# A change to a kernel

A Trainium2 kernel in raw Bass. Each change is traced through the code before it is run; then its result is given, and at the end why.

## The inputs

From the reference program:

~~~python
kernel_name = 'mk_xattn_ffn_d1_seqx_r4_4fec20'
~~~

The reference program's inputs, by name, type and shape:

~~~text
x: float32 [2, 1024, 256]
ctx_1024: float32 [2, 64, 256]
mask_BxS2_bk0: bool [2, 64]
L0_xattn_ln_x_w: float32 [256]
L0_xattn_ln_x_b: float32 [256]
L0_xattn_ln_l_w: float32 [256]
L0_xattn_ln_l_b: float32 [256]
L0_xattn_Wq: float32 [256, 512]
L0_xattn_Wkv: float32 [256, 1024]
L0_xattn_q_scale: float32 [64]
L0_xattn_k_scale: float32 [64]
L0_xattn_Wo: float32 [512, 256]
L0_xattn_ln_o_w: float32 [256]
L0_xattn_ln_o_b: float32 [256]
L0_ffn_router_w: float32 [256, 16]
L0_ffn_expert_bias: float32 [16]
L0_ffn_shared_w1: float32 [1, 256, 1024]
L0_ffn_shared_w2: float32 [1, 256, 1024]
L0_ffn_shared_w3: float32 [1, 1024, 256]
L0_ffn_routed_w1: float32 [16, 256, 256]
L0_ffn_routed_w2: float32 [16, 256, 256]
L0_ffn_routed_w3: float32 [16, 256, 256]
~~~

## The kernel

This version passes the check below. Parts that the changes do not touch are left out, as marked.

~~~python
from contextlib import ExitStack
import concourse.bass as bass
from concourse import mybir
F32 = mybir.dt.float32
F32R = mybir.dt.float32r
I32 = mybir.dt.int32
ACT = mybir.ActivationFunctionType
ALU = mybir.AluOpType
AX = mybir.AxisListType
B, S, D = 2, 1024, 256
M = 64
H, DH = 8, 64
INNER = H * DH
P = 128
DK = D // P
TQ = S // P
TK = TQ + 1
NT = B * TQ
BH = B * H
QC = 512
CH = S // QC
SCALE = 8.0
LN_EPS, L2_EPS = 1e-5, 1e-12
MASKED = -1e30
E, HID = 16, 256
SH = 1024
SU = SH // P
GR = 512
RCOL = 32
RT = P // RCOL
RR = TQ // RT
NG = NT * P // GR
TOP = 2
NS = (TOP * NT * P + E * (P - 1)) // P
NGAT = 3
FAR = 99.0
PAIRS = B * H // 2
NCH = PAIRS * CH
BATCH = 3
PHASES = TK // BATCH
RING = 3
# ... lines 42 to 48 stand in the diff
    eng.wait_ge(sem, value)
def build(nc, x, ctx, mask, ln_x_w, ln_x_b, ln_l_w, ln_l_b, wq, wkv, q_scale, k_scale, wo,
          ln_o_w, ln_o_b, router_w, expert_bias, sw1, sw2, sw3, rw1, rw2, rw3, out, dbg=None):
    es = ExitStack()
    def sb(name, shape, dt=F32, stack=es):
        return stack.enter_context(nc.sbuf_tensor(name, shape, dt))
    def sem(name):
# ... lines 56 to 61 stand in the diff
    zero = sb("zero", [P, 1])
    zrow = sb("zrow", [P, D])
    lnw = sb("lnw", [P, 2, 2, DK])
    qks = sb("qks", [P, 2])
    maskf = sb("maskf", [P, B])
    mask_i = sb("mask_i", [M, B], I32)
    maskrow_i = sb("maskrow_i", [P, B, M], I32)
    wr = sb("wr", [P, DK, RCOL])
    ebias = sb("ebias", [P, E])
    exps = sb("exps", [P, NS + 1], I32)
    posi = sb("posi", [P, NT, TOP], I32)
    gate = sb("gate", [P, NT, TOP])
    st = sb("st", [P, 2, 6])
    mv = sb("mv", [P, 2, 2])
    sd = sb("sd", [P, 2, 1])
    rs = sb("rs", [P, 2, 1])
    first = ExitStack()
    wqkv = sb("wqkv", [P, DK, 3 * INNER], stack=first)
    xin = sb("xin", [P, 2, D], stack=first)
    xn = sb("xn", [P, 2, D], stack=first)
    xn2 = sb("xn2", [P, 2, D], stack=first)
    xT = sb("xT", [P, 2, DK, P], stack=first)
    sq = sb("sq", [P, 2, INNER], stack=first)
    ssq = sb("ssq", [P, 2 * H], stack=first)
    nrm = sb("nrm", [P, 2 * H], stack=first)
    rnr = sb("rnr", [P, 2 * H], stack=first)
    first_end = nc.sbuf_bytes_remaining
    first.close()
# ... lines 90 to 95 left out
    gat = [sb(f"slot_result{i}", [P, TOP, D], stack=moe) for i in range(NGAT)]
    moe.close()
    early = ExitStack()
    prob = sb("prob", [P, PROBS, 2, QC], stack=early)
    early.enter_context(nc.sbuf_tensor("rest_of_first", [P, (nc.sbuf_bytes_remaining - first_end) // 4], F32))
    att = ExitStack()
    on = sb("on", [P, TQ, B, INNER], stack=att)
    kn = sb("kn", [P, TK, B, INNER], stack=att)
    vn = sb("vn", [P, TK, B, INNER], stack=att)
    k_hi, k_lo, q_hi, q_lo = [], [], [], []
    for i in range(2):
        k_hi.append(sb(f"k_hi{i}", [P, TK * P], F32R, att))
        k_lo.append(sb(f"k_lo{i}", [P, TK * P], F32R, att))
        q_hi.append(sb(f"q_hi{i}", [P, S], F32R, att))
        q_lo.append(sb(f"q_lo{i}", [P, S], F32R, att))
# ... lines 111 to 122 stand in the diff
    att_end = nc.sbuf_bytes_remaining
    att.close()
    ffn = ExitStack()
    w3r = sb("w3r", [P, E, HID // P, D], stack=ffn)
    x2 = sb("x2", [P, NT, D], stack=ffn)
    xf = sb("xf", [P, NT, D], stack=ffn)
    xfT = sb("xfT", [P, DK, NT * P], stack=ffn)
    w12r = sb("w12r", [P, E, DK, 2 * HID], stack=ffn)
# ... lines 131 to 137 stand in the diff
    W12_AT = 4 * (B * H * TQ * DH + 3 * NT * D)
    CST_AT = 4 * (TQ + 2 * TK) * B * INNER
    rt.enter_context(nc.sbuf_tensor("below_consts", [P, CST_AT // 4], F32))
    below_bytes = nc.sbuf_bytes_remaining
    wo_sb = sb("wo_sb", [P, INNER // P, D], stack=rt)
    lno = sb("lno", [P, 2, D], stack=rt)
    xres = sb("xres", [P, 2, 2, D], stack=rt)
    yn = sb("yn", [P, 2, D], stack=rt)
    cst_bytes = below_bytes - nc.sbuf_bytes_remaining
    onehot = [sb(f"onehot{k}", [P, NT, E], stack=rt) for k in range(TOP)]
    logits = sb("logits", [P, RR, B * P], stack=rt)
    score = sb("score", [P, NT, E], stack=rt)
    sel = sb("sel", [P, NT, E], stack=rt)
    work = [sb(f"work{k}", [P, NT, E], stack=rt) for k in range(2)]
    best = sb("best", [P, NT], stack=rt)
# ... lines 153 to 166 left out
    rt_bytes = below_bytes - nc.sbuf_bytes_remaining
    PER_E = 4 * DK * 2 * HID
    OVER_C = (CST_AT - W12_AT) // PER_E
    OVER_R = (CST_AT + cst_bytes - W12_AT) // PER_E
    OVER_END = -(-(CST_AT + rt_bytes - W12_AT) // PER_E)
    rt.close()
    early.close()
    bank = [es.enter_context(nc.psum_tensor(f"bank{i}", [P, 512], F32)) for i in range(8)]
    ident_made, ln_loaded, w_loaded = sem("ident_made"), sem("ln_weights_loaded"), sem("projections_loaded")
    consts_loaded, consts_made, masks_made = sem("consts_loaded"), sem("consts_made"), sem("masks_made")
    xs_zeroed = sem("xs_zeroed")
    x_loaded, x_used, var_ready, rs_ready = sem("x_loaded"), sem("x_used"), sem("var_ready"), sem("rs_ready")
    xnorm_ready, xt_turned, xT_ready = sem("xnorm_ready"), sem("xt_turned"), sem("xT_ready")
    q_made, k_made, v_made = sem("q_made"), sem("k_made"), sem("v_made")
    sq_ready, ssq_ready, nrm_ready = sem("sq_ready"), sem("ssq_ready"), sem("nrm_ready")
    q_used, k_used, v_used = sem("q_used"), sem("k_used"), sem("v_used")
    ring_made, ring_used, hi_ready = sem("ring_made"), sem("ring_used"), sem("hi_ready")
# ... lines 184 to 189 stand in the diff
    xf_ready, xf_turned, xf_moved = sem("xf_ready"), sem("xf_turned"), sem("xf_moved")
    logits_made, logits_ready, logits_turned = sem("logits_made"), sem("logits_ready"), sem("logits_turned")
    d_consts, score_ready, taken_ready, counts_made, routed = (sem("d_consts"), sem("score_ready"),
                                                              sem("taken_ready"), sem("counts_made"), sem("routed"))
    placed, gates_ready, scattered = sem("placed"), sem("gates_ready"), sem("scattered")
    w12s_loaded, w3s_loaded, wr_loaded = sem("w12s_loaded"), sem("w3s_loaded"), sem("routed_weights_loaded")
    hid_made, sil_ready, hid_ready, ysh_made, ysh_added = (sem("hid_made"), sem("sil_ready"), sem("hid_ready"),
                                                         sem("ysh_made"), sem("ysh_added"))
    slot_loaded = [sem(f"slot_loaded{i}") for i in range(4)]
    slot_turned, slotT_ready, w_placed, rh_made = (sem("slot_turned"), sem("slotT_ready"), sem("w_placed"),
                                                   sem("rh_made"))
    rsil_ready, rg_ready, ry_made, yo_ready = sem("rsil_ready"), sem("rg_ready"), sem("ry_made"), sem("yo_ready")
    yo_stored = [sem(f"yo_stored{i}") for i in range(2)]
    gathered = [sem(f"gathered{i}") for i in range(NGAT)]
    combined, out_stored = sem("combined"), sem("out_stored")
# ... lines 205 to 222 left out
    TURN_AT = {0: (0, 1), 1: (2, 3, 4)}
    K_LEFT, K_RIGHT, Q_LEFT, Q_RIGHT, K_CTX = range(TURNS)
    ring_at, ring_order = {}, []
    def ring_put(*key):
        ring_at[key] = len(ring_order)
        ring_order.append(key)
    def ring_rounds(i, numbers):
        for r in numbers:
            if r is not None:
                ring_put("piece", i, r, 0)
                ring_put("piece", i, r, 1)
    for g in range(TURNS):
        ring_put("turn", 0, g)
    ring_rounds(0, range(NROUND))
    for i in range(PAIRS):
        ring_put("neg", i)
        for f in range(CH * PHASES):
            if i + 1 < PAIRS:
                for g in TURN_AT.get(f, ()):
                    ring_put("turn", i + 1, g)
                ring_rounds(i + 1, ROUNDS.get(f, ()))
            if f == PHASES:
                ring_put("sum", 2 * i)
# ... lines 246 to 251 stand in the diff
    LOW, HIGH = slice(0, DH), slice(DH, P)
    GB = NG - 1
    FIRST = 2
    EARLY = FIRST
    COUNT_AT = 15
    def beside(n):
        t = FIRST + n // 2
        return t if n >= 0 and n % 2 == 0 and t < TQ else None
    def cbanks(t, late=False):
        i = 4 if t == 0 else 2 if t == EARLY and not late else 6
        return bank[i], bank[i + 1]
    block = es.enter_context(nc.Block())
    @block.sync
    def _(sp):
        c = consts_loaded
        def load_x(t, kind):
            wait(sp, x_used, t)
            for b in range(B):
                if kind == "latent":
# ... lines 271 to 277 left out
            sp.dma_start(wqkv[:, k, INNER:], wkv[k * P:(k + 1) * P, :]).then_inc(w_loaded, 16)
        for r in range(2):
            sp.dma_start(qks[r * DH:(r + 1) * DH, 0:1], q_scale.rearrange("(p a) -> p a", a=1)).then_inc(c, 16)
            sp.dma_start(qks[r * DH:(r + 1) * DH, 1:2], k_scale.rearrange("(p a) -> p a", a=1)).then_inc(c, 16)
        for b in range(B):
            sp.dma_start(mask_i[:, b:b + 1], mask[b, :].rearrange("(m a) -> m a", a=1)).then_inc(c, 16)
        for r in (0, DH):
            sp.dma_start(maskrow_i[r:r + 1, :, :], mask.rearrange("(a b) m -> a b m", a=1)).then_inc(c, 16)
        sp.dma_start(ebias[:, :], expert_bias.rearrange("(a d) -> a d", a=1).to_broadcast([P, E])).then_inc(c, 16)
        sp.dma_start(wr[:, :, 0:E], router_w.rearrange("(k p) e -> p k e", p=P)).then_inc(c, 16)
        with sp.Fori(1, TQ) as t:
            load_x(t, "latent")
        load_x(TQ, "context")
        sp.wait_ge(masks_made, 1)
        for s in range(NS):
# ... lines 293 to 298 stand in the diff
        sp.dma_start(lno[:, 1, :], ln_o_b.rearrange("(a d) -> a d", a=1).to_broadcast([P, D])).then_inc(c_loaded, 16)
        def load_res(t):
            wait(sp, xres_used, t - 1)
            for b in range(B):
# ... lines 303 to 308 stand in the diff
            load_res(t)
        def load_w12(e):
            sp.dma_start(w12r[:, e, :, 0:HID], rw1[e].rearrange("(k p) h -> p k h", p=P)).then_inc(wr_loaded, 16)
            sp.dma_start(w12r[:, e, :, HID:], rw2[e].rearrange("(k p) h -> p k h", p=P)).then_inc(wr_loaded, 16)
        with sp.Fori(0, OVER_C) as e:
            load_w12(e)
        with sp.Fori(OVER_END, E) as e:
            load_w12(e)
        sp.wait_ge(y_made, TQ)
        with sp.Fori(0, E) as e:
            sp.dma_start(w3r[:, e, :, :], rw3[e].rearrange("(k p) d -> p k d", p=P)).then_inc(wr_loaded, 16)
        sp.wait_ge(xf_ready, TQ)
        for e in range(OVER_C, OVER_R):
            load_w12(e)
        sp.wait_ge(gates_ready, 1)
# ... lines 324 to 326 left out
        def slot(s, i, c):
            if inside(s + 3):
                wait(sp, slot_turned, s)
# ... lines 330 to 345 left out
    def _(pool):
        g = nc.gpsimd
        g.memset(half[:, :, :], -0.5)
        g.memset(eps[:, :, :], LN_EPS)
        g.memset(ident[:, :], 0.0)
        g.memset(wr[:, :, E:], 0.0)
        g.drain()
        g.affine_select(out=ident[:, :], in_=ident[:, :], compare_op=ALU.not_equal, fill=1.0,
                        base=0, pattern=[[-1, P]], channel_multiplier=1)
        g.drain().then_inc(ident_made, 1)
        def deviations(made, count, ready):
            pool.wait_ge(made, count)
            g.tensor_tensor(sd[:, :, :], mv[:, :, 1:2], eps[:, :, :], ALU.add)
            g.drain()
            g.tensor_tensor(rs[:, :, :], sd[:, :, :], half[:, :, :], ALU.pow).then_inc(ready, 1)
# ... lines 361 to 367 stand in the diff
        g.memset(maskrow[:, :, :].bitcast(F32), 0.0)
        g.drain()
        def stage_a(t):
            deviations(var_ready, 2 * t + 3, rs_ready)
            if not (isinstance(t, int) and t == TQ - 1):
                deviations(var_ready, 2 * t + 4, rs_ready)
        stage_a(0)
        pool.wait_ge(consts_loaded, 16 * NC_CONST)
        g.tensor_scalar(maskf[0:M, :], mask_i[:, :], -1.0, -MASKED, ALU.add, ALU.mult)
        for r in (0, DH):
            g.drain()
            g.tensor_scalar(maskrow[r:r + 1, :, :], maskrow_i[r:r + 1, :, :], -1.0, -MASKED, ALU.add, ALU.mult)
            g.drain()
            g.memset(firstrow[r:r + 1, :].bitcast(F32), 1.0)
            g.drain()
        g.tensor_scalar(qks[:, 0:1], qks[:, 0:1], SCALE, None, ALU.mult)
        for r in (0, DH):
            g.affine_select(out=own_tile[:, :], in_=own_tile[:, :], compare_op=ALU.not_equal, fill=1.0,
                            base=-r, pattern=[[-1, TQ]], channel_multiplier=1)
            g.drain()
        g.drain().then_inc(masks_made, 1)
        with pool.Fori(1, TQ - 1) as t:
            stage_a(t)
# ... lines 391 to 397 stand in the diff
            for kt in range(2, ADDS):
                pool.wait_ge(probs_ready, 2 * (n + kt + 1))
                pool.wait_ge(summed, ADDS * m + kt - 1)
                g.tensor_tensor(acc[:, m % 2, :, :], acc[:, m % 2, :, :], prob[:, (n + kt) % PROBS, :, :],
                                ALU.add).then_inc(summed, 1)
            pool.wait_ge(tail_ready, m + 1)
            pool.wait_ge(summed, ADDS * (m + 1) - 1)
            g.tensor_tensor(acc[:, m % 2, :, :], acc[:, m % 2, :, :], tail[:, :, :], ALU.add).then_inc(summed, 1)
        pool.wait_ge(o_ready, NCH)
        g.memset(upper[:, :], 1.0)
        g.memset(allones[:, :], 1.0)
        g.iota(number_i[:, :], pattern=[[1, E]], base=-int(FAR), channel_multiplier=0)
        g.iota(slot_i[:, :], pattern=[[1, NS + 1]], base=0, channel_multiplier=0)
        g.drain()
        g.tensor_copy(number[:, :], number_i[:, :])
# ... lines 413 to 417 left out
        def add_bias(t):
            pool.wait_ge(xres_loaded[t % 2], 32 * (t // 2 + 1))
            g.tensor_tensor(xres[:, t % 2, :, :], xres[:, t % 2, :, :], lno[:, 1, :].unsqueeze(1).to_broadcast([P, 2, D]),
                            ALU.add).then_inc(xres_ready, 1)
# ... lines 422 to 436 left out
        for n in range(NT):
            wait(pool, combined, n - NGAT + 1)
# ... lines 439 to 443 left out
    def _(pe):
        mm_ = nc.tensor.matmul
        pe.wait_ge(ident_made, 1)
        def turn_x(t):
            pe.wait_ge(xnorm_ready, t + 1)
            for c in range(B):
                for k in range(DK):
                    last = nc.tensor.transpose(bank[c][:, k * P:(k + 1) * P], xn2[:, c, k * P:(k + 1) * P], ident[:, :])
                last.then_inc(xt_turned, 1)
        def project(n, c, j):
            made, used = ((q_made, q_used), (k_made, k_used), (v_made, v_used))[j]
            pe.wait_ge(xT_ready, n + 1)
            wait(pe, used, n - 1)
            for k in range(DK):
                last = mm_(bank[2 + 3 * c + j][:, :], xT[:, c, k, :], wqkv[:, k, j * INNER:(j + 1) * INNER],
# ... lines 459 to 461 left out
        def stage_a(t):
            for j in range(3):
                project(2 * t, 0, j)
            for j in range(2):
                project(2 * t + 1, 1, j)
            turn_x(t + 1)
            project(2 * t + 1, 1, 2)
        pe.wait_ge(w_loaded, 16 * 2 * DK)
        pair_loop(pe, stage_a, TQ)
        for c in range(B):
            for j in (1, 2):
                project(NT + c, c, j)
        pe.wait_ge(q_used, NT)
        pe.wait_ge(k_used, NT + B)
        pe.wait_ge(v_used, NT + B)
# ... lines 477 to 483 stand in the diff
            cols = slice(j * P, (j + 1) * P)
            src, first, n = {K_LEFT: (kn, 0, 4), K_RIGHT: (kn, 4, 4), K_CTX: (kn, TQ, 1),
                             Q_LEFT: (on, 0, 4), Q_RIGHT: (on, 4, 4)}[g]
            dst = ring_slot("turn", i, g)
            for a in range(n):
                last = nc.tensor.transpose(dst[:, a * P:(a + 1) * P], src[:, first + a, b, cols], ident[:, :])
            last.then_inc(ring_made, 1)
        def piece_round(i, r):
            p, b = i % 2, i // (PAIRS // B)
            two = [ring_slot("piece", i, r, h) for h in range(2)]
# ... lines 494 to 507 stand in the diff
                        start=True, stop=False, skip_group_check=True)
                for t in range(TQ):
                    for h, rows in enumerate((LOW, HIGH)):
                        last = mm_(two[h][:, t * M:(t + 1) * M], q_hi[p][rows, t * P:(t + 1) * P],
                                   k_hi[p][rows, S:S + M], start=False, stop=(t == TQ - 1), skip_group_check=True)
                        if t == TQ - 1:
                            last.then_inc(ring_made, 1)
        def turn_neg(i):
            dst = ring_slot("neg", i)
            pe.wait_ge(neg_ready, i + 1)
            nc.tensor.transpose(dst[:, 0:P], zneg[:, :, :].rearrange("p a d -> p (a d)"), ident[:, :])\
                .then_inc(ring_made, 1)
        def score_slot(i, s):
            p = i % 2
            c, kt = divmod(s, TK)
            n = SLOTS * i + s
            keys, queries = slice(kt * P, (kt + 1) * P), slice(c * QC, (c + 1) * QC)
# ... lines 525 to 531 stand in the diff
                        stop=False)
# ... lines 533 to 539 stand in the diff
        def weigh(n):
            m, kt = divmod(n, TK)
            i = m // CH
# ... lines 543 to 549 stand in the diff
            last.then_inc(pv_done, 1)
        def total(m):
# ... lines 552 to 558 stand in the diff
        for r in range(NROUND):
            piece_round(0, r)
        def stage_b(i):
            more = i + 1 < PAIRS
            turn_neg(i)
            for f in range(CH * PHASES):
                rounds = ROUNDS.get(f, (None,) * 4) if more else (None,) * 4
                if more:
                    for g in TURN_AT.get(f, ()):
                        turn_heads(i + 1, g)
                if rounds[0] is not None:
                    piece_round(i + 1, rounds[0])
                for a in range(BATCH):
                    score_slot(i, BATCH * f + a)
                    if rounds[a + 1] is not None:
                        piece_round(i + 1, rounds[a + 1])
                for a in range(BATCH):
                    n = SLOTS * i + BATCH * (f - 1) + a
                    if n >= 0:
                        weigh(n)
                if f == PHASES:
# ... lines 580 to 582 left out
        for i in range(PAIRS):
            stage_b(i)
        for a in range(BATCH):
            weigh(SLOTS * PAIRS - BATCH + a)
        total(NCH - 1)
        pe.wait_ge(o_ready, NCH)
        pe.wait_ge(c_loaded, 48)
        def project_o(t):
# ... lines 591 to 594 left out
            for c in range(B):
                for j in range(4):
                    last = mm_(cbanks(t)[0][:, c * D:(c + 1) * D], on[:, t, c, j * P:(j + 1) * P], wo_sb[:, j, :],
# ... lines 598 to 608 left out
        def route(r):
            pe.wait_ge(xf_moved, RT * (r + 1))
            pe.wait_ge(y_used, RT * (r + 1))
            for k in range(DK):
                for i in range(RT):
                    t = RT * r + i
                    last = mm_(bank[6][i * RCOL:(i + 1) * RCOL, 0:B * P], wr[:, k, :],
                               xfT[:, k, 2 * t * P:(2 * t + 2) * P], start=(k == 0), stop=(k == DK - 1))
            last.then_inc(logits_made, 1)
        def turn_logits():
            pe.wait_ge(logits_ready, RR)
            for r in range(RR):
                for c in range(B):
                    j = B * r + c
                    last = nc.tensor.transpose(bank[6][:, j * P:(j + 1) * P], logits[:, r, c * P:(c + 1) * P],
# ... lines 624 to 629 left out
        def count_tokens():
# ... lines 631 to 633 left out
            mm_(bank[6][:, 0:E], upper[:, :], taken[:, :], start=True, stop=True)
            mm_(bank[7][:, 0:E], allones[:, :], taken[:, :], start=True, stop=True).then_inc(counts_made, 1)
        def hidden(g, u):
            n = SU * g + u
            wait(pe, hid_ready, n - 1)
            for w in range(2):
                for k in range(DK):
                    last = mm_(bank[2 * (u % 2) + w][:, :], w12s[:, k, w, u * P:(u + 1) * P],
                               xfT[:, k, bass.ds(g * GR, GR)], start=(k == 0), stop=(k == DK - 1))
            last.then_inc(hid_made, 1)
        def down(g, u, beside_pair=None):
            pe.wait_ge(hid_ready, SU * g + u + 1)
            if u == 0:
                wait(pe, ysh_added, g)
                pe.wait_ge(w3s_loaded, 16)
            for j in range(4):
                if j == 2 and beside_pair is not None:
                    turn_xf(beside_pair)
                last = mm_(bank[4 + j // 2][:, (j % 2) * D:(j % 2 + 1) * D], gsh[:, u % 2, j * P:(j + 1) * P],
# ... lines 653 to 681 left out
        def turn_slot(s, i, c):
            pe.wait_ge(slot_loaded[c % 4], 16 * (i + c // 4 + 1))
            for k in range(DK):
                last = nc.tensor.transpose(bank[c % 2][:, k * P:(k + 1) * P], xsl[:, c % 4, k * P:(k + 1) * P],
                                           ident[:, :])
            last.then_inc(slot_turned, 1)
        def slot_hidden(s, p):
            pe.wait_ge(slotT_ready, s + 1)
            pe.wait_ge(w_placed, s + 1)
            wait(pe, rg_ready, s - 1)
            for j in range(2 * HID // P):
                for k in range(DK):
                    last = mm_(bank[2 + p][:, j * P:(j + 1) * P], w_slot[:, p, k, j * P:(j + 1) * P], xsT[:, p, k, :],
                               start=(k == 0), stop=(k == DK - 1))
            last.then_inc(rh_made, 1)
        def slot_down(s, p):
            e = nc.tensor.value_load(exps[0:1, bass.ds(s, 1)], min_val=0, max_val=E - 1)
            pe.wait_ge(rg_ready, s + 1)
            wait(pe, yo_ready, s - 1)
            for k in range(HID // P):
                last = mm_(bank[6 + p][:, 0:D], rgT[:, p, k * P:(k + 1) * P], w3r[:, e, k, :],
# ... lines 703 to 716 left out
    def _(act):
        a = nc.scalar.activation
        for kind, vecs in enumerate(((ln_l_w, ln_l_b), (ln_x_w, ln_x_b))):
            for i, vec in enumerate(vecs):
                for k in range(DK):
                    act.dma_start(lnw[:, kind, i, k:k + 1],
                                  vec[k * P:(k + 1) * P].rearrange("(p a) -> p a", a=1)).then_inc(ln_loaded, 16)
        def affine(n, c, kind):
            act.wait_ge(xt_turned, n + 1)
            wait(act, v_made, n - 1)
            for k in range(DK):
                last = a(xT[:, c, k, :], bank[c][:, k * P:(k + 1) * P], ACT.Identity,
                         scale=lnw[:, kind, 0, k:k + 1], bias=lnw[:, kind, 1, k:k + 1])
            last.then_inc(xT_ready, 1)
        def square(n, c, i):
            wait(act, ssq_ready, n)
            act.wait_ge((q_made, k_made)[i], n + 1)
            a(sq[:, i, :], bank[2 + 3 * c + i][:, :], ACT.Square).then_inc(sq_ready, 1)
        def keep_v(t, n, c):
            act.wait_ge(v_made, n + 1)
            a(vn[:, t, c, :], bank[4 + 3 * c][:, :], ACT.Copy).then_inc(v_used, 1)
# ... lines 738 to 763 left out
        def round_heads(i, g):
            p = i % 2
            u = ring_at[("turn", i, g)]
            act.wait_ge(ring_made, u + 1)
            if g in (Q_LEFT, Q_RIGHT):
                cols = slice((g - Q_LEFT) * QC, (g - Q_LEFT + 1) * QC)
                last = a(q_hi[p][:, cols], ring_bank(u)[:, :], ACT.Copy, scale=qks[:, 0:1])
            else:
                cols = slice(S, S + P) if g == K_CTX else slice(g * QC, (g + 1) * QC)
                last = a(k_hi[p][:, cols], ring_bank(u)[:, 0:cols.stop - cols.start], ACT.Copy, scale=qks[:, 1:2])
            last.then_inc(hi_ready, 1)
        def exponentials(i, s):
            n = SLOTS * i + s
            kt = s % TK
            old = n - PROBS
            wait(act, pv_done, old + 1)
            if old >= 0:
                m, k = divmod(old, TK)
                if k < ADDS:
                    act.wait_ge(summed, ADDS * m + max(k, 1))
                else:
                    act.wait_ge(tail_ready, m + 1)
            bias = maskf[:, i // (PAIRS // B):i // (PAIRS // B) + 1] if kt == TK - 1 else zero[:, :]
# ... lines 787 to 800 stand in the diff
            act.wait_ge(xf_turned, t + 1)
            src = cbanks(t, True)[1][:, :].rearrange("p (c k n) -> p k c n", c=B, k=DK)
            dst = xfT[:, :, 2 * t * P:(2 * t + 2) * P].rearrange("p k (c n) -> p k c n", c=B)
            a(dst, src, ACT.Copy).then_inc(xf_moved, 1)
        def copy_logits(r):
            act.wait_ge(logits_made, r + 1)
            a(logits[:, r, :], bank[6][:, 0:B * P], ACT.Copy).then_inc(logits_ready, 1)
        def make_scores():
            act.wait_ge(logits_turned, 1)
            for r in range(RR):
                src = bank[6][:, B * r * P:B * (r + 1) * P].rearrange("p (c i e) -> p i c e", c=B, e=RCOL)
                dst = score[:, RT * B * r:RT * B * (r + 1), :].rearrange("p (i c) e -> p i c e", c=B)
                last = a(dst, src[:, :, :, 0:E], ACT.Sigmoid)
            last.then_inc(score_ready, 1)
        for t in range(FIRST):
            copy_xfT(t)
        def shared(g):
            for u in range(SU):
# ... lines 819 to 825 left out
                wait(act, hid_ready, n - 1)
                a(sil[:, u % 2, :], bank[2 * (u % 2)][:, :], ACT.Silu).then_inc(sil_ready, 1)
# ... lines 828 to 831 left out
        def copy_slotT(s, p):
            act.wait_ge(slot_turned, s + 1)
            a(xsT[:, p, :, :], bank[p][:, 0:D].rearrange("p (k n) -> p k n", k=DK), ACT.Copy).then_inc(slotT_ready, 1)
        def slot_silu(s, p):
            act.wait_ge(rh_made, s + 1)
            wait(act, rg_ready, s - 1)
            a(sil[:, p, 0:HID], bank[2 + p][:, 0:HID], ACT.Silu).then_inc(rsil_ready, 1)
        def copy_result(s, p, before):
            act.wait_ge(ry_made, s + 1)
            wait(act, yo_stored[p], 16 * before)
            a(yo[:, p, :], bank[6 + p][:, 0:D], ACT.Copy).then_inc(yo_ready, 1)
# ... lines 843 to 854 left out
    def _(dve):
# ... lines 856 to 864 left out
        def normalise(dst, src, done):
            for c in range(B):
                last = v.tensor_scalar(dst(c), src(c), mv[:, c, 0:1], rs[:, c, :], ALU.subtract, ALU.mult)
            last.then_inc(done, 1)
        def sum_squares(n, latent, sq_at):
            for j, i in enumerate((0, 1) if latent else (1,)):
                dve.wait_ge(sq_ready, sq_at + j + 1)
                last = v.tensor_reduce(ssq[:, i * H:(i + 1) * H], sq[:, i, :].rearrange("p (h d) -> p h d", d=DH),
                                       AX.X, ALU.add)
            last.then_inc(ssq_ready, 1)
        def divide_qk(t, n, c, latent):
# ... lines 876 to 878 left out
            v.reciprocal(rnr[:, :], rnr[:, :])
            v.drain()
            for i, used, dst in ((0, q_used, on), (1, k_used, kn)) if latent else ((1, k_used, kn),):
                rows = dst[:, t, c, :].rearrange("p (h d) -> p h d", d=DH)
                v.tensor_tensor(rows, bank[2 + 3 * c + i][:, :].rearrange("p (h d) -> p h d", d=DH),
                                rnr[:, i * H:(i + 1) * H].unsqueeze(2).to_broadcast([P, H, DH]),
                                ALU.mult).then_inc(used, 1)
# ... lines 886 to 921 left out
        def split_heads(i, g):
            p = i % 2
            u = ring_at[("turn", i, g)]
            dve.wait_ge(hi_ready, TURNS * i + g + 1)
            if g in (Q_LEFT, Q_RIGHT):
                cols = slice((g - Q_LEFT) * QC, (g - Q_LEFT + 1) * QC)
                hi, lo, scale = q_hi[p], q_lo[p], qks[:, 0:1]
            else:
                cols = slice(S, S + P) if g == K_CTX else slice(g * QC, (g + 1) * QC)
                hi, lo, scale = k_hi[p], k_lo[p], qks[:, 1:2]
            v.scalar_tensor_tensor(lo[:, cols], ring_bank(u)[:, 0:cols.stop - cols.start], scale, hi[:, cols],
                                   ALU.mult, ALU.subtract).then_inc(ring_used, 1)
        def reduce_round(i, r):
            for h in range(2):
                u = ring_at[("piece", i, r, h)]
                dve.wait_ge(ring_made, u + 1)
                if r < CH * TQ:
                    t, c = divmod(r, CH)
                    v.tensor_reduce(mx[:, h, t, c:c + 1], ring_bank(u)[:, :], AX.X, ALU.max).then_inc(ring_used, 1)
                else:
                    v.tensor_reduce(mx[:, h, :, CH], ring_bank(u)[:, :].rearrange("p (t m) -> p t m", m=M), AX.X,
                                    ALU.max).then_inc(ring_used, 1)
        def negate(i):
            v.drain()
            v.tensor_reduce(mm[:, :, :], mx[:, :, :, :], AX.X, ALU.max)
            v.drain()
            if i:
                dve.wait_ge(ring_made, ring_at[("neg", i - 1)] + 1)
            v.tensor_scalar(zneg[:, :, 0:TQ], mm[:, :, :], -1.0, None, ALU.mult).then_inc(neg_ready, 1)
        def keep_neg(i):
            u = ring_at[("neg", i)]
            dve.wait_ge(ring_made, u + 1)
            wait(dve, scores_made, 2 * SLOTS * i)
            for z, done in enumerate((neg_row, ring_used)):
                n = TQ // CH
                v.tensor_tensor(neg_max[:, z * QC:(z + 1) * QC].rearrange("p (t c) -> p t c", c=P),
                                ring_bank(u)[:, 0:P].unsqueeze(1).to_broadcast([P, n, P]),
# ... lines 959 to 980 stand in the diff
            reduce_round(0, r)
        negate(0)
        def stage_b(i):
            more = i + 1 < PAIRS
            for f in range(CH * PHASES):
                if f == 0:
                    keep_neg(i)
                    if i:
                        add_tail(2 * i - 1)
                if f == PHASES:
                    add_tail(2 * i)
                if more:
                    for g in TURN_AT.get(f, ()):
                        split_heads(i + 1, g)
# ... lines 995 to 1004 stand in the diff
            stage_b(i)
        add_tail(NCH - 1)
        divide(NCH - 1)
        v.drain()
        dve.wait_ge(c_loaded, 48)
        def product(g, u):
            n = SU * g + u
            dve.wait_ge(sil_ready, n + 1)
            v.tensor_tensor(gsh[:, u % 2, :], sil[:, u % 2, :], bank[2 * (u % 2) + 1][:, :], ALU.mult).then_inc(hid_ready, 1)
        def add_shared(g):
            dve.wait_ge(ysh_made, g + 1)
            for j in range(2):
                rows = x2[:, 4 * g + 2 * j:4 * g + 2 * j + 2, :]
                last = v.tensor_tensor(rows, bank[4 + j][:, :].rearrange("p (c d) -> p c d", c=2), rows, ALU.add)
            last.then_inc(ysh_added, 1)
            v.drain()
        def stage_c(t):
# ... lines 1022 to 1024 left out
            for c in range(B):
                last = v.scalar_tensor_tensor(yn[:, c, :], y(c), mv[:, c, 0:1], lno[:, 0, :], ALU.subtract, ALU.mult)
# ... lines 1027 to 1030 left out
            for c in range(B):
                last = v.scalar_tensor_tensor(x2[:, 2 * t + c, :], yn[:, c, :], rs[:, c, :], xres[:, t % 2, c, :],
                                              ALU.mult, ALU.add)
# ... lines 1034 to 1055 left out
        def over_tiles(ap):
            return ap.unsqueeze(1).to_broadcast([P, NT, E])
        def over_experts(ap):
            return ap.unsqueeze(2).to_broadcast([P, NT, E])
        v.tensor_tensor(sel[:, :, :], score[:, :, :], over_tiles(ebias[:, :]), ALU.add)
        v.drain()
        for k in range(TOP):
# ... lines 1063 to 1066 left out
            v.tensor_tensor(work[0][:, :, :], work[0][:, :, :], over_tiles(number[:, :]), ALU.mult)
# ... lines 1068 to 1073 left out
            if k < TOP - 1:
                v.scalar_tensor_tensor(sel[:, :, :], onehot[k][:, :, :], MASKED, sel[:, :, :], ALU.mult, ALU.add)
                v.drain()
        v.tensor_tensor(work[0][:, :, :], onehot[0][:, :, :], onehot[1][:, :, :], ALU.add)
        v.drain()
        v.tensor_reduce(taken[:, :], work[0][:, :, :].rearrange("p n e -> p e n"), AX.X, ALU.add).then_inc(taken_ready, 1)
# ... lines 1080 to 1083 left out
        while step < NT:
            v.tensor_copy(work[1 - src][:, 0:step, :], work[src][:, 0:step, :])
            v.tensor_tensor(work[1 - src][:, step:NT, :], work[src][:, step:NT, :], work[src][:, 0:NT - step, :], ALU.add)
            v.drain()
            src, step = 1 - src, 2 * step
        before = work[src]
        shared_product()
        dve.wait_ge(counts_made, 1)
        v.tensor_scalar(tiles_f[:, :], bank[7][:, 0:E], float(P - 1), None, ALU.add)
# ... lines 1093 to 1102 left out
        while step < E:
            v.tensor_copy(ends[1 - src][:, 0:step], ends[src][:, 0:step])
            v.tensor_tensor(ends[1 - src][:, step:E], ends[src][:, step:E], ends[src][:, 0:E - step], ALU.add)
# ... lines 1106 to 1111 left out
        v.tensor_scalar(offs[:, :], offs[:, :], float(P), None, ALU.mult)
        v.drain()
        v.tensor_tensor(offs[:, :], offs[:, :], bank[6][:, 0:E], ALU.add)
        v.drain()
        v.tensor_tensor(before[:, :, :], before[:, :, :], over_tiles(offs[:, :]), ALU.add)
        v.drain()
        for k in range(TOP):
            v.tensor_tensor(sel[:, :, :], onehot[k][:, :, :], before[:, :, :], ALU.mult)
            v.drain()
            v.tensor_reduce(posf[:, :], sel[:, :, :], AX.X, ALU.add)
# ... lines 1122 to 1126 left out
        v.tensor_tensor(passed[:, :, :], end[0:1, :].unsqueeze(1).to_broadcast([1, NS + 1, E]),
                        slot_f[:, :].unsqueeze(2).to_broadcast([1, NS + 1, E]), ALU.is_le)
        v.drain()
        v.tensor_reduce(passed_sum[:, :], passed[:, :, :], AX.X, ALU.add)
# ... lines 1131 to 1136 left out
        for k in range(TOP):
            v.tensor_tensor(work[0][:, :, :], onehot[k][:, :, :], score[:, :, :], ALU.mult)
            v.drain()
            v.tensor_reduce(gate[:, :, k], work[0][:, :, :], AX.X, ALU.add)
# ... lines 1141 to 1147 left out
        def slot_product(s, p):
            dve.wait_ge(rsil_ready, s + 1)
            wait(dve, ry_made, s - 1)
            v.tensor_tensor(rgT[:, p, :], sil[:, p, 0:HID], bank[2 + p][:, HID:], ALU.mult).then_inc(rg_ready, 1)
# ... lines 1152 to 1161 left out
        def combine(n):
            dve.wait_ge(gathered[n % NGAT], 32 * (n // NGAT + 1))
            for k in range(TOP):
                last = v.scalar_tensor_tensor(x2[:, n, :], gat[n % NGAT][:, k, :], gate[:, n, k:k + 1], x2[:, n, :],
                                              ALU.mult, ALU.add)
# ... lines 1167 to 1186 left out
def kernel(**inputs):
# ... lines 1188 to 1192 left out
    for name in _INS:
# ... lines 1194 to 1197 left out
        args.append(nc.dram_tensor(f"in_{name}", a.shape, mybir.dt.from_np(a.dtype), kind="ExternalInput").ap())
    out = nc.dram_tensor("out", (B, S, D), F32, kind="ExternalOutput").ap()
# ... lines 1200 to 1202 left out
~~~

## The check

Each version is built for the chip and then run in the instruction-level simulator with its race detector on. The run must end, and the outputs must be finite and agree with the reference within bounds. A version can fail by a data race, a semaphore race, a deadlock, NaN or inf, wrong values, a read of memory that it has not written, or a refusal by the build. The simulator fills memory that was never written with NaN and refuses most reads of bytes that still belong to an earlier tile.

## Change 1, to the kernel above

~~~diff
--- before.py
+++ after.py
@@ -42,7 +42,8 @@
 SLOTS = CH * TK
 PROBS = 2 * BATCH
 TURNS = 5
-ADDS = TK - 2
+LAST = 3
+ADDS = TK - LAST
 def wait(eng, sem, value):
     if isinstance(value, int) and value <= 0:
         return
@@ -56,6 +57,7 @@
         return es.enter_context(nc.semaphore(name))
     xs_dram = nc.dram_tensor("slot_rows", (NS * P, D), F32, kind="Internal").ap()
     ys_dram = nc.dram_tensor("slot_results", (NS * P, D), F32, kind="Internal").ap()
+    rec_dram = nc.dram_tensor("row_sum_reciprocals", (2, 2 * QC), F32, kind="Internal").ap()
     ident = sb("ident", [P, P])
     half = sb("half", [P, 2, 1])
     eps = sb("eps", [P, 2, 1])
@@ -111,12 +113,14 @@
     neg_max = sb("neg_max", [P, S], F32R, att)
     acc = sb("acc", [P, 2, 2, QC], stack=att)
     tail = sb("tail", [P, 2, QC], stack=att)
-    rec = sb("rec", [P, QC], stack=att)
+    rec = sb("rec", [P, 2, QC], stack=att)
+    o_raw = sb("o_raw", [P, 2, QC], stack=att)
+    spread = sb("spread", [P, 2 * QC // P], stack=att)
+    spread_rec = sb("spread_rec", [P, 2 * QC // P], stack=att)
     zneg = sb("zneg", [P, 2, DH], stack=att)
     maskrow = sb("maskrow", [P, B, M], F32R, att)
     firstrow = sb("firstrow", [P, P], F32R, att)
     ones_r = sb("ones_r", [P, P], F32R, att)
-    ones = sb("ones", [P, DH], stack=att)
     mx = sb("mx", [P, 2, TQ, CH + 1], stack=att)
     mm = sb("mm", [P, 2, TQ], stack=att)
     own_tile = sb("own_tile", [P, TQ], stack=att)
@@ -131,7 +135,8 @@
     w3s = sb("w3s", [P, SU, D], stack=ffn)
     sil = sb("sil", [P, 2, GR], stack=ffn)
     gsh = sb("gsh", [P, 2, GR], stack=ffn)
-    assert nc.sbuf_bytes_remaining <= att_end
+    if nc.sbuf_bytes_remaining > att_end:
+        ffn.enter_context(nc.sbuf_tensor("rest_of_att", [P, (nc.sbuf_bytes_remaining - att_end) // 4], F32))
     w12s = sb("w12s", [P, DK, 2, SH], stack=ffn)
     ffn.close()
     rt = ExitStack()
@@ -184,6 +189,8 @@
     neg_ready, neg_row = sem("neg_ready"), sem("neg_row")
     scores_made, probs_ready, pv_done = sem("scores_made"), sem("probs_ready"), sem("pv_done")
     summed, tail_ready, o_ready = sem("summed"), sem("tail_ready"), sem("o_ready")
+    sum_kept, o_kept, sum_spread = sem("sum_kept"), sem("o_kept"), sem("sum_spread")
+    rec_ready, rec_stored, rec_loaded = sem("rec_ready"), sem("rec_stored"), sem("rec_loaded")
     c_loaded, xres_ready, xres_used = sem("c_loaded"), sem("xres_ready"), sem("xres_used")
     xres_loaded = [sem(f"xres_loaded{i}") for i in range(2)]
     y_made, y_used, cvar_ready, crs_ready = sem("y_made"), sem("y_used"), sem("cvar_ready"), sem("crs_ready")
@@ -246,6 +253,10 @@
             if f == 0 and i:
                 ring_put("sum", 2 * i - 1)
     ring_put("sum", NCH - 1)
+    def ring_freed(n):
+        return sum(key[0] != "sum" for key in ring_order[:n])
+    def ring_kept(n):
+        return sum(key[0] == "sum" for key in ring_order[:max(n, 0)])
     def ring_bank(u):
         return bank[4 + u % RING]
     O_BANK = 7
@@ -293,6 +304,22 @@
             sp.dma_start(xs_dram[s * P:(s + 1) * P, :], zrow[:, :]).then_inc(xs_zeroed, 16)
         for w, src in enumerate((sw1, sw2)):
             sp.dma_start(w12s[:, :, w, :], src[0].rearrange("(k p) h -> p k h", p=P)).then_inc(w12s_loaded, 16)
+        def spread_sums(m):
+            sp.wait_ge(sum_kept, m + 1)
+            wait(sp, rec_ready, m)
+            for rows in (LOW, HIGH):
+                sp.dma_start(spread[rows, :], rec[rows.start:rows.start + 1, m % 2, :]
+                             .rearrange("a (p c) -> a p c", c=2 * QC // P)).then_inc(sum_spread, 16)
+        def repeat_rec(m):
+            sp.wait_ge(rec_ready, m + 1)
+            sp.dma_start(rec_dram[m % 2, :].rearrange("(p c) -> p c", p=P), spread_rec[:, :]).then_inc(rec_stored, 16)
+            sp.wait_ge(rec_stored, 16 * (m + 1))
+            for h, rows in enumerate((LOW, HIGH)):
+                sp.dma_start(rec[rows, m % 2, :], rec_dram[m % 2:m % 2 + 1, h * QC:(h + 1) * QC].to_broadcast([DH, QC]))\
+                    .then_inc(rec_loaded, 16)
+        for m in range(NCH - 3):
+            spread_sums(m)
+            repeat_rec(m)
         sp.wait_ge(scores_made, 2 * SLOTS * (PAIRS - 1))
         sp.dma_start(wo_sb[:, :, :], wo.rearrange("(k p) d -> p k d", p=P)).then_inc(c_loaded, 16)
         sp.dma_start(lno[:, 0, :], ln_o_w.rearrange("(a d) -> a d", a=1).to_broadcast([P, D])).then_inc(c_loaded, 16)
@@ -303,6 +330,9 @@
                 sp.dma_start(xres[:, t % 2, b, :], x[b, bass.ds(t * P, P), :]).then_inc(xres_loaded[t % 2], 16)
         load_res(0)
         load_res(1)
+        for m in range(NCH - 3, NCH - 1):
+            spread_sums(m)
+            repeat_rec(m)
         sp.wait_ge(o_ready, NCH)
         sp.dma_start(w3s[:, :, :], sw3[0].rearrange("(u p) d -> p u d", p=P)).then_inc(w3s_loaded, 16)
         for t in range(2, TQ):
@@ -361,7 +391,7 @@
         deviations(var_ready, 1, rs_ready)
         deviations(var_ready, 2, rs_ready)
         g.memset(firstrow[:, :].bitcast(F32), 0.0)
-        for buf, value in ((maskf, MASKED), (zrow, 0.0), (own_tile, 0.0), (zero, 0.0), (ones, 1.0)):
+        for buf, value in ((maskf, MASKED), (zrow, 0.0), (own_tile, 0.0), (zero, 0.0)):
             g.memset(buf[:, :], value)
         g.memset(zneg[:, :, :], 0.0)
         g.memset(ones_r[:, :].bitcast(F32), 1.0)
@@ -391,7 +421,8 @@
         stage_a(TQ - 1)
         for m in range(NCH):
             n = TK * m
-            wait(pool, o_ready, m - 1)
+            if m >= 2:
+                pool.wait_ge(ring_made, ring_at[("sum", m - 2)] + 1)
             pool.wait_ge(probs_ready, 2 * (n + 2))
             g.tensor_tensor(acc[:, m % 2, :, :], prob[:, n % PROBS, :, :], prob[:, (n + 1) % PROBS, :, :],
                             ALU.add).then_inc(summed, 1)
@@ -477,7 +508,9 @@
         pe.wait_ge(masks_made, 1)
         def ring_slot(*key):
             u = ring_at[key]
-            wait(pe, ring_used, u + 1 - RING)
+            if u >= RING:
+                wait(pe, ring_used, ring_freed(u + 1 - RING))
+                wait(pe, sum_kept, ring_kept(u + 1 - RING))
             return ring_bank(u)
         def turn_heads(i, g):
             b, j = divmod(i, PAIRS // B)
@@ -494,14 +527,14 @@
             if r < CH * TQ:
                 t, c = divmod(r, CH)
                 if r == 0:
-                    pe.wait_ge(ring_used, ring_at[("turn", i, Q_LEFT)] + 1)
+                    pe.wait_ge(ring_used, ring_freed(ring_at[("turn", i, Q_LEFT)] + 1))
                 if t == TQ // 2 and c == 0:
-                    pe.wait_ge(ring_used, ring_at[("turn", i, Q_RIGHT)] + 1)
+                    pe.wait_ge(ring_used, ring_freed(ring_at[("turn", i, Q_RIGHT)] + 1))
                 for h, rows in enumerate((LOW, HIGH)):
                     mm_(two[h][:, :], q_hi[p][rows, t * P:(t + 1) * P], k_hi[p][rows, c * QC:(c + 1) * QC],
                         start=True, stop=True).then_inc(ring_made, 1)
             else:
-                pe.wait_ge(ring_used, ring_at[("turn", i, K_CTX)] + 1)
+                pe.wait_ge(ring_used, ring_freed(ring_at[("turn", i, K_CTX)] + 1))
                 for h, rows in enumerate((LOW, HIGH)):
                     mm_(two[h][:, :].rearrange("p (t m) -> p t m", m=M), firstrow[rows, :],
                         maskrow[rows, b, :].unsqueeze(1).to_broadcast([DH, TQ, M]),
@@ -525,7 +558,7 @@
             two = bank[2 * (n % 2)], bank[2 * (n % 2) + 1]
             wait(pe, probs_ready, 2 * (n - 1))
             if s == 0:
-                pe.wait_ge(ring_used, ring_at[("turn", i, K_CTX)] + 1)
+                pe.wait_ge(ring_used, ring_freed(ring_at[("turn", i, K_CTX)] + 1))
             for lhs, rhs in ((k_hi[p], q_hi[p]), (k_hi[p], q_lo[p]), (k_lo[p], q_hi[p])):
                 for h, rows in enumerate((LOW, HIGH)):
                     mm_(two[h][:, :], lhs[rows, keys], rhs[rows, queries], start=(lhs is k_hi[p] and rhs is q_hi[p]),
@@ -533,7 +566,7 @@
             if s == 0:
                 pe.wait_ge(neg_row, i + 1)
             if s == TK:
-                pe.wait_ge(ring_used, ring_at[("neg", i)] + 1)
+                pe.wait_ge(ring_used, ring_freed(ring_at[("neg", i)] + 1))
             for h, rows in enumerate((LOW, HIGH)):
                 mm_(two[h][:, :], ones_r[rows, :], neg_max[rows, queries], start=False, stop=True)\
                     .then_inc(scores_made, 1)
@@ -543,7 +576,7 @@
             b, j = divmod(i, PAIRS // B)
             pe.wait_ge(probs_ready, 2 * (n + 1))
             if kt == 0:
-                wait(pe, o_ready, m)
+                wait(pe, o_kept, m)
             for h, rows in enumerate((LOW, HIGH)):
                 last = mm_(bank[O_BANK][rows, :], vn[:, kt, b, (2 * j + h) * DH:(2 * j + h + 1) * DH],
                            prob[:, n % PROBS, h, :], start=(kt == 0), stop=(kt == TK - 1))
@@ -552,7 +585,7 @@
             dst = ring_slot("sum", m)
             pe.wait_ge(summed, ADDS * (m + 1))
             for h, rows in enumerate((LOW, HIGH)):
-                last = mm_(dst[rows, :], ones[:, :], acc[:, m % 2, h, :], start=True, stop=True)
+                last = mm_(dst[rows, :], ones_r[:, 0:DH].bitcast(F32), acc[:, m % 2, h, :], start=True, stop=True)
             last.then_inc(ring_made, 1)
         for g in range(TURNS):
             turn_heads(0, g)
@@ -787,14 +820,28 @@
             for h in range(2):
                 act.wait_ge(scores_made, 2 * n + h + 1)
                 a(prob[:, n % PROBS, h, :], bank[2 * (n % 2) + h][:, :], ACT.Exp, bias=bias).then_inc(probs_ready, 1)
+        def keep_sum(m):
+            u = ring_at[("sum", m)]
+            act.wait_ge(ring_made, u + 1)
+            wait(act, o_ready, m - 1)
+            a(rec[:, m % 2, :], ring_bank(u)[:, :], ACT.Copy).then_inc(sum_kept, 1)
+        def keep_o(m):
+            act.wait_ge(pv_done, TK * (m + 1))
+            a(o_raw[:, m % 2, :], bank[O_BANK][:, :], ACT.Copy).then_inc(o_kept, 1)
         for g in range(TURNS):
             round_heads(0, g)
         def stage_b(i):
             for s in range(SLOTS):
-                if s % BATCH == 0 and i + 1 < PAIRS:
-                    for g in TURN_AT.get(s // BATCH, ()):
+                f, a_ = divmod(s, BATCH)
+                if a_ == 0 and i + 1 < PAIRS:
+                    for g in TURN_AT.get(f, ()):
                         round_heads(i + 1, g)
+                m = 2 * i - 1 if f == 1 else 2 * i if f == PHASES + 1 else -1
+                if a_ == 0 and m >= 0:
+                    keep_sum(m)
                 exponentials(i, s)
+                if a_ == 0 and m >= 0:
+                    keep_o(m)
         for i in range(PAIRS):
             stage_b(i)
         def copy_xfT(t):
@@ -959,22 +1006,33 @@
                                 own_tile[:, z * n:(z + 1) * n].unsqueeze(2).to_broadcast([P, n, P]),
                                 ALU.mult).then_inc(done, 1)
         def add_tail(m):
-            n = TK * m + TK - 2
+            n = TK * m + ADDS
             dve.wait_ge(probs_ready, 2 * (n + 2))
             wait(dve, summed, ADDS * m)
-            v.tensor_tensor(tail[:, :, :], prob[:, n % PROBS, :, :], prob[:, (n + 1) % PROBS, :, :],
-                            ALU.add).then_inc(tail_ready, 1)
+            v.tensor_tensor(tail[:, :, :], prob[:, n % PROBS, :, :], prob[:, (n + 1) % PROBS, :, :], ALU.add)
+            v.drain()
+            dve.wait_ge(probs_ready, 2 * (n + LAST))
+            v.tensor_tensor(tail[:, :, :], tail[:, :, :], prob[:, (n + 2) % PROBS, :, :], ALU.add).then_inc(tail_ready, 1)
         def divide(m):
             i, c = divmod(m, CH)
             b, j = divmod(i, PAIRS // B)
-            u = ring_at[("sum", m)]
-            dve.wait_ge(ring_made, u + 1)
-            v.reciprocal(rec[:, :], ring_bank(u)[:, :]).then_inc(ring_used, 1)
-            v.drain()
-            dve.wait_ge(pv_done, TK * (m + 1))
-            v.tensor_tensor(on[:, 4 * c:4 * c + 4, b, j * P:(j + 1) * P],
-                            bank[O_BANK][:, :].rearrange("p (t q) -> p t q", q=P),
-                            rec[:, :].rearrange("p (t q) -> p t q", q=P), ALU.mult).then_inc(o_ready, 1)
+            if m == NCH - 1:
+                u = ring_at[("sum", m)]
+                dve.wait_ge(ring_made, u + 1)
+                v.reciprocal(rec[:, m % 2, :], ring_bank(u)[:, :])
+                v.drain()
+                dve.wait_ge(pv_done, TK * (m + 1))
+                o = bank[O_BANK][:, :]
+            else:
+                dve.wait_ge(rec_loaded, 32 * (m + 1))
+                dve.wait_ge(o_kept, m + 1)
+                o = o_raw[:, m % 2, :]
+            v.tensor_tensor(on[:, 4 * c:4 * c + 4, b, j * P:(j + 1) * P], o.rearrange("p (t q) -> p t q", q=P),
+                            rec[:, m % 2, :].rearrange("p (t q) -> p t q", q=P), ALU.mult).then_inc(o_ready, 1)
+        def invert_sums(m):
+            dve.wait_ge(sum_spread, 32 * (m + 1))
+            wait(dve, rec_stored, 16 * m)
+            v.reciprocal(spread_rec[:, :], spread[:, :]).then_inc(rec_ready, 1)
         for g in range(TURNS):
             split_heads(0, g)
         for r in range(NROUND):
@@ -995,10 +1053,11 @@
                     for r in ROUNDS.get(f, ()):
                         if r is not None:
                             reduce_round(i + 1, r)
-                if f == PHASES:
-                    divide(2 * i)
-                if f == 0 and i:
-                    divide(2 * i - 1)
+                for m, first in ((2 * i - 1, 0), (2 * i, PHASES)):
+                    if f == first + 1 and m >= 0:
+                        invert_sums(m)
+                    if f == first + 2 and m >= 0:
+                        divide(m)
             if more:
                 negate(i + 1)
         for i in range(PAIRS):
~~~

### Trace

1. The hunks, in order.
- Constants: `LAST = 3`, and `ADDS` goes from 7 to 6 (TK = 9).
- `rec_dram` (2 x 1024 floats) is new.
- SBUF in `att`: `rec` doubles; `o_raw`, `spread` and `spread_rec` are new; `ones` goes. In `ffn` a pad replaces the assert.
- Semaphores: `sum_kept`, `o_kept`, `sum_spread`, `rec_ready`, `rec_stored`, `rec_loaded`.
- `ring_freed` and `ring_kept` split the count of ring entries released.
- SP: `spread_sums` and `repeat_rec` for m = 0..12, then 13..14.
- Pool: the memset of `ones` goes; the `acc` reuse wait becomes `ring_made` of sum m-2.
- PE: ring waits use the split counts, `weigh` waits on `o_kept`, and `total` uses `ones_r`.
- ACT: `keep_sum` and `keep_o` (bank 7) are placed in `stage_b`.
- DVE: `add_tail` adds three tiles, `divide` reads copies, `invert_sums` is new, and divides move to later phases.

2. Space. `att` before: on, kn, vn 106496; k/q 34816; neg_max 4096; acc 8192; tail 4096; rec 2048; zneg, maskrow, firstrow, ones_r 2048; ones 256; mx, mm, own_tile 288. That makes 162336. The change adds 2048 + 4096 + 64 - 256 = 5952, giving 168288. `ffn` up to `gsh` is 163840, so the pad is 4448 and `w12s` (16384) follows. The `first` region is 24768 and the permanent tiles about 2964, or about 3200 if each is rounded to 32 bytes. The total is about 212404 to 212632. The Trainium skill's SBUF page gives 224 KiB less 16 KiB of descriptor scratch, which is 212992. It fits by a few hundred bytes.

3. Overlap of `ffn` tiles with the moved `att` tiles. `sil` and `gsh` span 155648..163840, over `tail`, `rec` and part of `o_raw`. They are first written after `hid_made`, and PE passes `pe.wait_ge(o_ready, NCH)` before that. Every read of `rec` and `o_raw` precedes the sixteenth `o_ready`, so this closes.

4. `tail` and `acc`. `add_tail(m)` starts at tile 9m+6, waits for 2(9m+8) probabilities, drains, then waits for 2(9m+9). Tiles 6, 7 and 8 are summed there; Pool adds 0..5 and the tail, six `summed` increments per m. `wait(dve, summed, ADDS * m)` covers Pool's last read of `tail`. In `exponentials`, `k < ADDS` now selects tiles 0..5, and the others wait on `tail_ready`. For `acc`, sum m-2 having raised `ring_made` means its matmuls have finished reading. All consistent.

5. The sum path. `keep_sum` writes `rec[:, m % 2, :]` after `o_ready` reaches m-1, that is, after divide m-2 has read that half. `spread_sums` waits `sum_kept` m+1 and `rec_ready` m; row 0 and row 64 each give 512 values as 64 x 8. `invert_sums` waits for 32(m+1), and SP waits for the store before reading `rec_dram`. The two repeats write `rec` after the spread DMAs have finished reading, through `rec_ready`. No two unordered DMAs share a count here.

6. New matmul operand: `ones_r[:, 0:DH].bitcast(F32)` is filled by `g.memset(ones_r[:, :].bitcast(F32), 1.0)` before `masks_made`, which PE awaits. It holds the same 1.0 values as the removed `ones`.

7. Ring accounting. Sums no longer raise `ring_used`, except that sum 15 raises neither counter. It is the last entry, and `ring_slot` looks back three places, so it is never counted. DVE frees the other entries in ring order and ACT keeps sums in order, so the thresholds are meaningful. Whether each release can arrive is a separate question.

8. Pair i = 0. Sum 0 is put at f = 3 and `keep_sum(0)` runs at s = 12 (f = 4). `TURN_AT` has no entry for f = 4, so ACT has no turn to wait for before that copy. Before the copy it needs exponentials up to slot 11, whose scores PE issues in f = 3, before the sum. This closes.

9. Pair i = 1, where the odd sum comes in. The ring order is built by
`if f == 0 and i:` / `ring_put("sum", 2 * i - 1)`
at the end of f = 0. Call the index of sum 1 U. With `TURN_AT = {0: (0, 1), 1: (2, 3, 4)}` the next entries, at f = 1, are the turns of pair 2: g = 2 at U+1, g = 3 at U+2, g = 4 at U+3. Turns are put before the rounds of the same f, so nothing lies between.

10. PE at f = 1 of pair 1 calls `turn_heads(i + 1, g)` for g = 2, 3, 4 before any score slot. Each takes `ring_slot`. For g = 4, u = U+3, and the line
`wait(pe, sum_kept, ring_kept(u + 1 - RING))`
counts sums in `ring_order[:U+1]`. That slice ends with index U, so it holds sums 0 and 1: PE needs `sum_kept` >= 2. This is the true bank dependence too, since U+3 and U share a bank.

11. ACT at s = 3 of pair 1 has f = 1 and `a_` = 0. The first statement is
`for g in TURN_AT.get(f, ()):` / `round_heads(i + 1, g)`
and only after it comes `keep_sum(m)` with m = 2*1-1 = 1. `round_heads(2, 4)` does `act.wait_ge(ring_made, u + 1)` with u = U+3, so it needs U+4 ring entries made.

12. Can either side be released? `ring_made` is raised once per ring entry by PE, in program order: after g = 3 it stands at U+3. Entry U+3 is the one PE is holding back. `sum_kept` is raised only in `keep_sum`; at this point it is 1, from m = 0. The second increment is behind ACT's wait. PE waits for ACT's `keep_sum(1)`; ACT waits for PE's turn g = 4. No other engine raises either semaphore. The call of `total` in PE's f = 0 is in left-out lines, but the cycle does not hinge on it: if the sum were made later the wait would be no easier.

13. Was the cycle there before? The old release of a sum was `v.reciprocal(...).then_inc(ring_used, 1)` in DVE's `divide(2 * i - 1)` at f = 0, ahead of DVE's `split_heads` of f = 1. DVE did not need turn 4 first, so no cycle existed. Moving the release to ACT behind `round_heads` creates it.

14. Remaining places, briefly. `keep_o` raises `o_kept` after bank 7 is complete, and `weigh` with kt = 0 waits for it. SP's `scores_made` wait of 252 comes after m = 12, which belongs to pair 6, so it would be satisfiable. The shape of the spread DMA's source, [1, 64, 8] against [64, 8], has equal element counts; whether the builder accepts it cannot be settled from the printed lines.

15. Weighing. The cycle of steps 9 to 12 is fixed by program order on PE and ACT and is met in pair 1 on every schedule. Space is tight but fits, and no earlier race was found. The forecast is a hang: PE stuck on `sum_kept`, ACT stuck on `ring_made`.

Verdict before the run: it deadlocks (chance of passing: 4 in 100).

### Result

The version deadlocked.

~~~text
DeadlockException: Deadlock detected!
simulate(): machine quiescent with 46 timeline(s) still parked — deadlock:
  core 0 I-152: parked on SemWait { wait: SyncWait { sync_type: semaphore, id: 134, ant_name: Some("sum_kept"), wait_mode: sem_ge_imm, wait_value: Some(2), wait_reg: None }, receive_overhead_ns: 0 }
  core 0 I-1848: parked on SemWait { wait: SyncWait { sync_type: semaphore, id: 134, ant_name: Some("sum_kept"), wait_mode: sem_ge_imm, wait_value: Some(2), wait_reg: None }, receive_overhead_ns: 29 }
~~~

## Trying a fix

Step 12 found this cycle. Both printed waits, I-152 and I-1848, want `sum_kept` at 2; they fit `ring_slot` on PE and `spread_sums(1)` on SP, though no engine is named. Only `keep_sum(1)` supplies it, so it must precede ACT's `round_heads` at f = 1.

~~~diff
--- before.py
+++ after.py
@@ -834,10 +834,10 @@
             for s in range(SLOTS):
                 f, a_ = divmod(s, BATCH)
+                m = 2 * i - 1 if f == 1 else 2 * i if f == PHASES + 1 else -1
+                if a_ == 0 and m >= 0:
+                    keep_sum(m)
                 if a_ == 0 and i + 1 < PAIRS:
                     for g in TURN_AT.get(f, ()):
                         round_heads(i + 1, g)
-                m = 2 * i - 1 if f == 1 else 2 * i if f == PHASES + 1 else -1
-                if a_ == 0 and m >= 0:
-                    keep_sum(m)
                 exponentials(i, s)
                 if a_ == 0 and m >= 0:
~~~

ACT now copies the odd sum before it needs turn g = 4. That sum needs only the previous tail, Pool's adds and, likely, `total` at the end of PE's f = 0, none of which waits for the new turns. The `o_ready` wait in `keep_sum` refers to a divide in the previous pair. Counts and space are unchanged. The new DMA path has not yet run to its end, so a hidden race remains the main risk; a pass is more likely. Chance of passing: 85 in 100.

The patched version passed the check.

The run confirms that the reordered ACT program ends with right values and that the new DMA path runs clean; it was not run on a chip. The patch cures the fault. It gives up running the phase-1 `round_heads` calls ahead of the copy of the odd sum. The forecast's "needs only" is false: `total` also waits in `ring_slot` for freed entries. Its place in PE's phase 0 was a guess at left-out lines.

## Why change 1 failed

The rule: an engine that frees a ring slot must do so before it waits for the entry that reuses the slot. Entries U and U+RING share a bank, and turn 4 of the next pair lies exactly RING places after the odd sum. Before the change, DVE's `divide(2 * i - 1)` released that sum in phase 0, ahead of its phase-1 `split_heads`. A chip would hang too: both waits are on semaphores raised only behind the other engine's wait, and the debugging page of the Trainium skill lists unsatisfiable waits among the causes of hangs.

The trace in hindsight. The forecast was right. Steps 9 to 12 decided it: ring order, PE's threshold of 2, ACT's order, and the absence of another raiser. ACT's wait on `ring_made` is not printed in the message; it follows from the code, and the pass of the patched version, which moves `keep_sum` alone, bears it out.

Step 2's `ffn` pad is right: 168288 - 163840 = 4448. Its total rested on unprinted padding; the run got past the build, so space and step 14's spread-DMA shape are settled for the builder, and the patched version's right values cover what that DMA moves. Two details of the trace are off, and neither bears on the verdict. Step 2's permanent tiles come to 2972 bytes as printed, 8 more than its 2964, and each tile rounded to 32 bytes they come to 3200, so each of its two totals is 8 low: they should read 212412 and 212640, which still fit. Step 5's last sentence is false as worded: the two spread DMAs of one m share `sum_spread`, and the two repeats share `rec_loaded`, with nothing ordering them. That is harmless, because DVE waits for the full 32 * (m + 1) of each.

To carry over. When the release of a shared ring slot moves to another engine, place it in that engine's program before any wait for the entry that reuses the slot or for a later entry, and trace the first pair in which the slot is reused that soon.
